# A change to a kernel

A Trainium2 kernel in raw Bass. Each change is traced through the code before it is run; then its result is given, and at the end why.

## The inputs

From the reference program:

~~~python
kernel_name = 'mk_xattn_ffn_d2_seqx_r8_df4a0a'
~~~

The reference program's inputs, by name, type and shape:

~~~text
x: float32 [64, 64, 128]
ctx_768: float32 [64, 64, 96]
mask_BxS_bf1: bool [64, 64]
mask_BxS2_bf1: bool [64, 64]
L0_xattn_Wq: float32 [128, 128]
L0_xattn_Wk: float32 [96, 128]
L0_xattn_Wv: float32 [96, 128]
L0_xattn_W_film_in: float32 [128, 256]
L0_xattn_b_film_in: float32 [256]
L0_xattn_W_film_out: float32 [128, 256]
L0_xattn_b_film_out: float32 [256]
L0_xattn_g_norm_in: float32 [128]
L0_xattn_b_norm_in: float32 [128]
L0_xattn_g_norm_out: float32 [128]
L0_xattn_b_norm_out: float32 [128]
L0_xattn_g_ffn: float32 [128]
L0_xattn_b_ffn: float32 [128]
L0_xattn_W1: float32 [128, 512]
L0_xattn_b1: float32 [512]
L0_xattn_W2: float32 [512, 128]
L0_xattn_b2: float32 [128]
L0_xattn_log_dt: float32 [128]
L0_xattn_A_re: float32 [128, 64]
L0_xattn_A_im: float32 [128, 64]
L0_xattn_C_re: float32 [128, 64]
L0_xattn_C_im: float32 [128, 64]
L0_xattn_D_skip: float32 [128]
L0_xattn_mod_gate: float32 []
L0_ffn_rw1: float32 [128, 512]
L0_ffn_rb1: float32 [512]
L0_ffn_rw2: float32 [512, 8]
L0_ffn_rb2: float32 [8]
L0_ffn_ew1: float32 [8, 128, 512]
L0_ffn_eb1: float32 [8, 512]
L0_ffn_ew2: float32 [8, 512, 128]
L0_ffn_eb2: float32 [8, 128]
L1_xattn_Wq: float32 [128, 128]
L1_xattn_bq: float32 [128]
L1_xattn_Wk: float32 [96, 128]
L1_xattn_bk: float32 [128]
L1_xattn_Wv: float32 [96, 128]
L1_xattn_bv: float32 [128]
L1_xattn_Wo: float32 [128, 128]
L1_xattn_bo: float32 [128]
L1_xattn_scale: float32 [1]
L1_ffn_Wg: float32 [8, 128]
L1_ffn_W1: float32 [8, 256, 128]
L1_ffn_b1: float32 [8, 256]
L1_ffn_A1: float32 [8, 16, 128]
L1_ffn_B1: float32 [8, 256, 16]
L1_ffn_W2: float32 [8, 128, 256]
L1_ffn_b2: float32 [8, 128]
L1_ffn_A2: float32 [8, 16, 256]
L1_ffn_B2: float32 [8, 128, 16]
L1_ffn_W3: float32 [8, 256, 128]
L1_ffn_b3: float32 [8, 256]
L1_ffn_A3: float32 [8, 16, 128]
L1_ffn_B3: float32 [8, 256, 16]
~~~

## The kernel

This version passes the check below. Parts that the changes do not touch are left out, as marked.

~~~python
from contextlib import ExitStack
import numpy as np
import concourse.bass as bass
from concourse import mybir
F32 = mybir.dt.float32
U8 = mybir.dt.uint8
I32 = mybir.dt.int32
U32 = mybir.dt.uint32
F32R = mybir.dt.float32r
ALU = mybir.AluOpType
ACT = mybir.ActivationFunctionType
AX = mybir.AxisListType
P = 128
B, T, D = 64, 64, 128
DC = 96
NT = B * T // P
TB = 4
NBLK = NT // TB
H0, DH0 = 4, 32
H1, DH1 = 16, 8
# ... lines 21 to 68 left out
class Chip:
    def __init__(self, nc, ctx):
        self.nc, self.ctx = nc, ctx
        self.own, self.before = [], []
# ... lines 73 to 76 left out
    def sem(self, name):
        self.own.append(self.nc.alloc_semaphore(name=name))
# ... lines 79 to 84 left out
        self.own, self.before = [], self.own
class Tile:
    def __init__(self, t, k, j, fixed):
        self.t, self.k, self.j, self.fixed = t, k, j, fixed
    def by(self, d):
        q = self.j + d
        return Tile(self.t + d, self.k + q // 2, q % 2, self.fixed)
    def real(self):
        return not self.fixed or 0 <= self.t < NT
# ... lines 94 to 101 left out
def march(slot, first, last):
    for t in range(first, last):
        slot(Tile(t, t // 2, t % 2, True))
def after(eng, sem, n):
    if not isinstance(n, int) or n > 0:
        eng.wait_ge(sem, n)
def wide(ap, shape):
    return ap.to_broadcast(shape)
# ... lines 110 to 132 left out
    pool.tensor_tensor(r, v, w["half"][:, 0:n], ALU.pow).then_inc(done, 1)
# ... lines 134 to 137 left out
def setup(nc, C, A, G):
    with ExitStack() as ctx:
# ... lines 140 to 166 left out
        with nc.Block() as block:
            @block.sync
            def _(sp):
                xv = A["x"].rearrange("(n b) t d -> (b t) n d", b=2)
                for k in range(4):
                    sp.dma_start(G.X[:, 8 * k:8 * k + 8, :], xv[:, 8 * k:8 * k + 8, :]).then_inc(x_loaded[k], 16)
# ... lines 173 to 194 left out
            def _(pool):
                pool.memset(G.ident[:], 0.0).then_inc(s["zero"], 1)
# ... lines 197 to 200 left out
                pool.affine_select(out=G.ident[:], in_=G.ident[:], compare_op=ALU.not_equal, fill=1.0,
                                   base=0, pattern=[[-1, P]], channel_multiplier=1).then_inc(s["ident"], 1)
                pool.affine_select(out=G.triu[:], in_=G.triu[:], compare_op=ALU.is_gt, fill=0.0,
                                   base=0, pattern=[[1, P]], channel_multiplier=-1).then_inc(s["ident"], 1)
                for e in range(NE):
                    pool.memset(G.iota8[:, e:e + 1], float(e - NE)).then_inc(s["ident"], 1)
                pool.memset(kpad[:, 0:T], 0.0).then_inc(s["ident"], 1)
                pool.memset(G.half[:], -0.5).then_inc(s["ident"], 1)
# ... lines 209 to 232 left out
            def _(pe):
                pe.wait_ge(s["ident"], 1)
                pe.wait_ge(s["vec"], 16 * len(VEC))
                pe.transpose(psv[:, 0:NVEC], vrow[:], G.ident[0:NVEC, 0:NVEC]).then_inc(s["vec_ps"], 1)
                pe.wait_ge(s["tmf"], 1)
                pe.transpose(pst[:, 0:NT], tmf[:], G.ident[0:NT, 0:NT]).then_inc(s["tm_ps"], 1)
                pe.wait_ge(s["wv"], 16)
                pe.transpose(psw[:, 0:DC], G.wv[:], G.ident[0:DC, 0:DC]).then_inc(s["wvt_ps"], 1)
# ... lines 241 to 244 left out
            def _(act):
# ... lines 246 to 258 left out
                act.activation(G.vec[:], psv[:, 0:NVEC], ACT.Copy).then_inc(s["vec_sb"], 1)
                act.wait_ge(s["vec_sb"], 1)
                at = VEC["L0_xattn_log_dt"][0]
                act.activation(G.dt[:], G.vec[:, at:at + 1], ACT.Exp).then_inc(s["exp"], 1)
                act.wait_ge(s["args"], 1)
                act.activation(kt[:, 3, :], kt[:, 0, :], ACT.Exp).then_inc(s["exp"], 1)
# ... lines 265 to 267 left out
                for t in range(NT):
                    act.activation(G.XT[:, t, :], G.X[:, t, :], ACT.Identity, scale=w["rstd"][:, t:t + 1],
                                   bias=shift[:, t:t + 1])
                act.wait_ge(s["tm_ps"], 1)
                act.activation(G.tmask[:], pst[:, 0:NT], ACT.Copy, scale=1.0 / H0).then_inc(s["vec_sb"], 1)
                act.wait_ge(s["wvt_ps"], 1)
                act.activation(wvt[:], psw[:, 0:DC], ACT.Copy).then_inc(s["wvt"], 1)
                act.wait_ge(s["fold_ps"], 1)
                act.activation(G.filmw[0:DC, :], psw[0:DC, :], ACT.Copy).then_inc(s["fold"], 1)
            @block.vector
            def _(dve):
# ... lines 279 to 289 left out
                dve.wait_ge(s["exp"], 1)
# ... lines 291 to 304 left out
                dve.wait_ge(s["exp"], 2)
# ... lines 306 to 350 left out
                dve.wait_ge(s["ident"], 11)
# ... lines 352 to 359 left out
def first_attention(nc, C, A, G):
    scale = 1.0 / float(np.sqrt(DH0).astype(np.float32))
    with ExitStack() as ctx:
        def two(name, shape):
            return [C.sb(f"{name}{j}", shape, ctx=ctx) for j in range(2)]
        cs, cb = two("cs", [P, DC]), two("cb", [P, DC])
        xf, cf = two("xf", [D, P]), two("cf", [DC, P])
        qt, kb = two("qt", [P, P]), two("kb", [P, 2, H0, T])
        sc, wk_, m8 = two("sc", [P, H0, T]), two("work", [P, H0, T]), two("m8", [P, H0, 4, 8])
        dd, ee, pr = two("dd", [P, H0, T]), two("ee", [P, H0, T]), two("pr", [P, H0, T])
# ... lines 370 to 383 left out
        with nc.Block() as block:
            @block.sync
            def _(sp):
                def rows(t):
                    return ctx_v[bass.ds(t * P, P), :]
                def slot(x):
# ... lines 390 to 398 left out
            def _(pool):
# ... lines 400 to 404 left out
                def slot(x):
# ... lines 406 to 417 left out
                    if a.real():
                        pool.wait_ge(s["turned_sb"], a.t + 1)
# ... lines 420 to 431 left out
            def _(pe):
                pe.wait_ge(s["zero"], 8)
                def slot(x):
                    turn, qk, score, attn, vec, film = (x.by(d) for d in (3, 2, 1, -1, -2, -3))
                    if turn.real():
# ... lines 437 to 440 left out
                        pe.transpose(psa[j][0:DC, P:2 * P], cs[j][:], G.ident[:]).then_inc(s["turned"], 1)
# ... lines 442 to 451 left out
                    if qk.real():
                        j = qk.j
                        pe.wait_ge(s["turned_sb"], qk.t + 1)
                        pe.matmul(psa[j][:, 256:384], G.wq[:], xf[j][:], start=True, stop=True)
                        pe.matmul(psa[j][:, 384:512], G.wk[:], cf[j][:], start=True, stop=True).then_inc(s["qk"], 1)
                    if score.real():
# ... lines 458 to 460 left out
                        for b2 in range(2):
                            mm = pe.matmul(pss[j][T * b2:T * b2 + T, 0:H0 * T], qt[j][:, T * b2:T * b2 + T],
                                           kb[j][:, b2, :, :], start=True, stop=True)
                        mm.then_inc(s["scores"], 1)
                    if attn.real():
                        pe.wait_ge(s["attn"], attn.t + 1)
                        after(pe, s["u_sb"], attn.t - 1)
                        pe.transpose(psb[attn.j][:, 0:P], at[attn.j][:], G.ident[:]).then_inc(s["attn_turned"], 1)
                march(slot, -3, NT + 3)
            @block.scalar
            def _(act):
                act.preload_act_table(ACT.Exp)
                copy = lambda out, in_: act.activation(out, in_, ACT.Copy)
                def slot(x):
                    turn, qk, attn, vec, film = (x.by(d) for d in (3, 2, -1, -2, -3))
                    if turn.real():
                        j = turn.j
                        act.wait_ge(s["turned"], turn.t + 1)
                        after(act, s["ctx_kept"], turn.t - 1)
                        copy(xf[j][:], psa[j][:, 0:P])
                        copy(cf[j][:], psa[j][0:DC, P:2 * P]).then_inc(s["turned_sb"], 1)
# ... lines 482 to 484 left out
                    if x.real():
                        act.wait_ge(s["diff"], x.t + 1)
                        act.activation(ee[x.j][:], dd[x.j][:], ACT.Exp, scale=scale).then_inc(s["exp"], 1)
# ... lines 488 to 508 left out
            def _(dve):
# ... lines 510 to 530 left out
                def slot(x):
                    t, j, p = x.t, x.j, x.by(-1)
                    if p.real():
                        dve.wait_ge(s["exp"], p.t + 1)
# ... lines 535 to 538 left out
                    if x.real():
                        dve.wait_ge(s["scores"], t + 1)
                        dve.tensor_tensor(sc[j][:], pss[j][:, 0:H0 * T].rearrange("p (h g) -> p h g", h=H0),
                                          wide(G.pen[:, t:t + 1, :], [P, H0, T]), ALU.add).then_inc(s["scores_sb"], 1)
# ... lines 543 to 548 left out
                    if p.real():
                        own.wait(summed)
                        inverse = own.did(dve.reciprocal(rs[p.j][:, 1, :], rs[p.j][:, 0, :]))
                    if x.real():
                        done = [replace(x, 0, sc[j], h, found) for h in range(2)]
                    if p.real():
                        own.wait(inverse)
# ... lines 556 to 564 left out
def convolution(nc, C, A, G):
    CH = 16
    NG = D // CH
    with ExitStack() as ctx:
# ... lines 569 to 576 left out
        with nc.Block() as block:
# ... lines 578 to 609 left out
            def _(pe):
# ... lines 611 to 617 left out
                with pe.Fori(0, NG // 2) as i:
                    for j in range(2):
# ... lines 620 to 622 left out
                        for c in range(CH):
                            mm = pe.matmul(psy[j][:, c, :], toe[j][:, c, :], G.XM[:, :, bass.ds(g * CH + c, 1)],
                                           start=True, stop=True)
                        mm.then_inc(s["y"], 1)
            @block.scalar
            def _(act):
                act.sem_inc(s["rev_sb"], 2)
                act.preload_act_table(ACT.Copy)
                with act.Fori(0, NBLK // 2) as i:
                    for j in range(2):
                        b = i * 2 + j
                        act.wait_ge(s["rev"], b + 1)
                        act.activation(G.XM[:, bass.ds(b * TB, TB), :], psr[j][:], ACT.Copy).then_inc(s["rev_sb"], 1)
# ... lines 636 to 645 left out
def fold_weights(C, A, G, ctx):
    NC = HE // P
    def two(name, shape):
        return [C.sb(f"fold_{name}{j}", shape, ctx=ctx) for j in range(2)]
# ... lines 650 to 671 left out
    def tensor(pe, e):
# ... lines 673 to 679 left out
        pe.transpose(psb2[0:R, 0:P], b2r[j][:], G.ident[:]).then_inc(s["bt"], 1)
# ... lines 681 to 687 left out
        for c in range(NC):
            o = psb2[:, c * D:(c + 1) * D]
            pe.matmul(o, w2r[j][:, c * P:(c + 1) * P], G.ident[:], start=True, stop=False)
            mm = pe.matmul(o, a2[j][:, c * P:(c + 1) * P], bt[j][:, 2 * NC, :], start=False, stop=True)
        mm.then_inc(s["w"], 1)
    def scalar(act, e):
# ... lines 694 to 696 left out
        act.activation(bt[j][:, 2 * NC, :], psb2[0:R, 0:P], ACT.Copy).then_inc(s["bt_sb"], 1)
        act.wait_ge(s["w"], e + 1)
        act.activation(G.w13[:, e, :, :, :].rearrange("d m c p -> d (m c p)"), psb[:], ACT.Copy)
        act.activation(G.w2[:, e, :, :].rearrange("p c d -> p (c d)"), psb2[:, 0:NC * D], ACT.Copy).then_inc(s["w_sb"], 1)
    return sync, tensor, scalar
def turn_rows(nc, C, A, G, tag, gather=False):
    with ExitStack() as ctx:
        def two(name, shape):
            return [C.sb(f"{tag}{name}{j}", shape, ctx=ctx) for j in range(2)]
# ... lines 706 to 712 left out
        s = {n: C.sem(tag + n) for n in ("sum0", "sum1", "var", "root", "xs", "turned", "turned_sb", "dve", "pool")}
# ... lines 714 to 717 left out
        with nc.Block() as block:
# ... lines 719 to 736 left out
            def _(dve):
                step = Steps(dve, s["dve"])
                def stats(b):
                    block_statistics(dve, step, G.X[:, b * TB:(b + 1) * TB, :], part(b)).then_inc(s["var"], 1)
                def give(b):
                    after(dve, s["turned"], b - 1)
                    normalise_block(dve, xs[b % 2], G.X[:, b * TB:(b + 1) * TB, :], part(b)).then_inc(s["xs"], 1)
# ... lines 744 to 764 left out
            def _(pe):
                for b in range(NBLK):
# ... lines 767 to 770 left out
                    for k in range(TB):
                        mm = pe.transpose(pst[b % 2][:, k * P:(k + 1) * P], xs[b % 2][:, k, :], G.ident[:])
                    mm.then_inc(s["turned"], 1)
            @block.scalar
            def _(act):
                act.preload_act_table(ACT.Copy)
                for b in range(NBLK):
                    if gather:
                        fold_scalar(act, b)
                    act.wait_ge(s["turned"], b + 1)
                    act.activation(G.XF[:, b * TB * P:(b + 1) * TB * P], pst[b % 2][:], ACT.Copy).then_inc(s["turned_sb"], 1)
# ... lines 782 to 809 left out
def first_mlp_and_router(nc, C, A, G, clear, load):
# ... lines 811 to 813 left out
    with ExitStack() as ctx:
        def two(name, shape):
            return [C.sb(f"{name}{j}", shape, ctx=ctx) for j in range(2)]
# ... lines 817 to 836 left out
        s = {n: C.sem("mlp_" + n) for n in (
            "weights", "xs", "turned", "xf", "y", "y_taken", "biased", "xn", "turned1", "xf1", "logits",
            "d", "exp", "sel", "pos", "dve", "pool", "spare", "zeros", "cleared")}
# ... lines 840 to 843 left out
        with nc.Block() as block:
# ... lines 845 to 860 left out
            def _(pool):
# ... lines 862 to 866 left out
                for t in range(-2, NBLK + 1):
# ... lines 868 to 871 left out
                    if blk(t + 2):
                        rows = slice((t + 2) * TB, (t + 3) * TB)
                        pool.wait_ge(s["xs"], t + 3)
                        pool.tensor_tensor(G.XT[:, rows, :], G.XT[:, rows, :], wide(b2[:].unsqueeze(1), [P, TB, D]), ALU.add)
                        pool.tensor_tensor(G.X[:, rows, :], G.X[:, rows, :], wide(bout[:].unsqueeze(1), [P, TB, D]), ALU.add).then_inc(s["biased"], 1)
            @block.tensor
            def _(pe):
                pe.wait_ge(s["weights"], 8 * 16)
                for t in range(-1, NBLK + 3):
                    if blk(t + 1):
# ... lines 882 to 885 left out
                        for k in range(TB):
                            mm = pe.transpose(pst[:, k * P:(k + 1) * P], xs[j][:, k, :], G.ident[:])
                        mm.then_inc(s["turned"], 1)
# ... lines 889 to 893 left out
                    if blk(t - 3):
                        b = t - 3
                        for c in range(NH):
                            pe.wait_ge(r_sb[c], b + 1)
                            for k in range(TB):
                                mm = pe.matmul(psl[:, 0, b * TB + k, :], rs[b % 2][:, c, k * P:(k + 1) * P], rw2[:, c, :],
                                               start=(c == 0 and k == 0), stop=(c == NH - 1), skip_group_check=True)
                        mm.then_inc(s["logits"], 1)
                    if blk(t - 2):
# ... lines 903 to 905 left out
                        for k in range(TB):
                            mm = pe.transpose(pst[:, k * P:(k + 1) * P], G.XT[:, b * TB + k, :], G.ident[:])
                        mm.then_inc(s["turned1"], 1)
                    if blk(t):
                        after(pe, s["y_taken"], t - 1)
                        for c in range(NH):
                            pe.wait_ge(h_sb[c], t + 1)
                            for k in range(TB):
                                mm = pe.matmul(psy[t % 2][:, k, :], hs[t % 2][:, c, k * P:(k + 1) * P], w2[:, c, :],
                                               start=(c == 0 and k == 0), stop=(c == NH - 1), skip_group_check=True)
                        mm.then_inc(s["y"], 1)
# ... lines 917 to 926 left out
            def _(act):
                act.preload_act_table(ACT.Gelu)
                for t in range(-1, NBLK + 2):
                    if blk(t + 1):
                        act.wait_ge(s["turned"], t + 2)
                        act.activation(xf[(t + 1) % 2][:], pst[:], ACT.Identity, scale=G.vec[:, gv:gv + 1],
                                       bias=G.vec[:, bv:bv + 1]).then_inc(s["xf"], 1)
                    if blk(t):
                        for c in range(NH):
                            act.wait_ge(h_ps[c], t + 1)
                            act.activation(hs[t % 2][:, c, :], psh[c][:], ACT.Gelu, bias=G.vec[:, b1 + c:b1 + c + 1]).then_inc(h_sb[c], 1)
                    if blk(t - 2):
# ... lines 939 to 941 left out
                        for c in range(NH):
                            act.wait_ge(r_ps[c], b + 1)
                            act.activation(rs[b % 2][:, c, :], psh[c][:], ACT.Relu, bias=G.vec[:, rb1 + c:rb1 + c + 1]).then_inc(r_sb[c], 1)
                act.wait_ge(s["d"], 1)
                act.activation(w["d"][:], w["d"][:], ACT.Exp).then_inc(s["exp"], 1)
            @block.vector
            def _(dve):
                step = Steps(dve, s["dve"])
                dve.wait_ge(s["weights"], 8 * 16)
                for t in range(-2, NBLK + 2):
                    close, last = t - 1, t - 2
                    if blk(last):
                        x, xt = (m[:, last * TB:(last + 1) * TB, :] for m in (G.X, G.XT))
# ... lines 955 to 968 left out
                    if blk(t + 2):
                        dve.wait_ge(root[0], b + 1)
                        after(dve, s["turned"], b - 1)
                        normalise_block(dve, xs[b % 2], x, st[0]).then_inc(s["xs"], 1)
                    if blk(close):
                        x = G.X[:, close * TB:(close + 1) * TB, :]
                        dve.wait_ge(root[1], close + 1)
                        step.then(normalise_block(dve, nb, xt, st[1]))
                        step.then(dve.tensor_tensor(nb[:], nb[:], wide(gout[:].unsqueeze(1), [P, TB, D]), ALU.mult))
# ... lines 978 to 981 left out
                step.then(dve.tensor_tensor(lg[:], psl[:, 0, :, :], wide(rb2[:].unsqueeze(1), [P, NT, NE]), ALU.add))
# ... lines 983 to 994 left out
                dve.wait_ge(s["exp"], 1)
# ... lines 996 to 1002 left out
                step.then(dve.tensor_tensor(sel[:], psl[:, 1, :, :], wide(base[:].unsqueeze(1), [P, NT, NE]), ALU.add))
                slot, keep = w["m"][:, 0, :], w["m"][:, 1, :]
                for k in range(2):
                    oh = w["oh"][k]
                    step.then(dve.tensor_tensor(lg[:], oh[:], sel[:], ALU.mult))
                    step.then(dve.tensor_reduce(slot, lg[:], AX.X, ALU.add))
                    step.then(dve.tensor_tensor(lg[:], oh[:], w["e"][:], ALU.mult))
                    step.then(dve.tensor_reduce(keep, lg[:], AX.X, ALU.add))
                    step.did(dve.tensor_tensor(G.prob[:, k, :], w["p"][:, k, :], keep, ALU.mult))
                    step.then(dve.tensor_tensor(slot, slot, keep, ALU.mult))
                    step.did(dve.tensor_copy(G.slot_out[:, k, :], slot))
                    step.then(dve.tensor_tensor(keep, spare[:, k, :], keep, ALU.mult))
                    step.then(dve.tensor_tensor(keep, spare[:, k, :], keep, ALU.subtract))
                    step.then(dve.tensor_tensor(slot, slot, keep, ALU.add))
                    step.then(dve.tensor_copy(G.slot_in[:, k, :], slot))
# ... lines 1018 to 1030 left out
def add_gated_biases(nc, C, G, tag, memory, beside=None):
    with ExitStack() as ctx:
# ... lines 1033 to 1036 left out
        s = {n: C.sem(tag + n) for n in ("gs", "turned", "turned_sb", "y", "x")}
        with nc.Block() as block:
# ... lines 1039 to 1043 left out
            def _(pe):
                pe.wait_ge(s["gs"], 1)
                for half in range(2):
                    for k in range(NBLK // 2):
                        b = half * (NBLK // 2) + k
                        mm = pe.transpose(pst[half][:, k, :], gs[:, b, :, :].rearrange("p k e -> p (k e)"), G.ident[:])
                    mm.then_inc(s["turned"], 1)
                for b in range(NBLK):
                    pe.wait_ge(s["turned_sb"], b // (NBLK // 2) + 1)
# ... lines 1053 to 1055 left out
            def _(act):
                for half in range(2):
                    act.wait_ge(s["turned"], half + 1)
                    act.activation(gt[:, half * NBLK // 2:(half + 1) * NBLK // 2, :], pst[half][:], ACT.Copy).then_inc(s["turned_sb"], 1)
            @block.vector
            def _(dve):
                dve.tensor_copy(gs[:, :, :, 0:NE], G.gate[:].rearrange("p (b k) e -> p b k e", k=TB)).then_inc(s["gs"], 1)
                for b in range(NBLK):
                    dve.wait_ge(s["y"], b + 1)
                    rows = G.X[:, b * TB:(b + 1) * TB, :]
# ... lines 1066 to 1075 left out
def first_experts(nc, C, A, G):
    eb1 = VEC["L0_ffn_eb1"][0]
    S = CAP // P
    with ExitStack() as ctx:
# ... lines 1080 to 1088 left out
        s = {n: C.sem("ex_" + n) for n in ("turned", "turned_sb", "y", "y_sb")}
# ... lines 1090 to 1096 left out
        with nc.Block() as block:
# ... lines 1098 to 1115 left out
            def _(pe):
                def turn(e):
                    pe.wait_ge(rows[e % 2], (e // 2 + 1) * 16)
                    after(pe, s["turned_sb"], e)
                    for k in range(S):
                        mm = pe.transpose(pst[:, k * P:(k + 1) * P], xr[e % 2][:, k, :], G.ident[:])
                    mm.then_inc(s["turned"], 1)
                turn(0)
                for e in range(NE):
                    j = e % 2
                    pe.wait_ge(loaded[j], (e // 2 + 1) * 32)
                    pe.wait_ge(s["turned_sb"], e + 1)
# ... lines 1128 to 1133 left out
                    for c in range(4):
                        pe.wait_ge(h_sb[c], e + 1)
                        for k in range(S):
                            mm = pe.matmul(psy[j][:, k, :], hs[j][:, c, k * P:(k + 1) * P], w2[j][:, c, :],
                                           start=(c == 0 and k == 0), stop=(c == 3), skip_group_check=True)
                    mm.then_inc(s["y"], 1)
            @block.scalar
            def _(act):
                act.preload_act_table(ACT.Relu)
                for e in range(NE):
                    after(act, s["y"], e - 1)
                    for c in range(4):
                        act.wait_ge(h_ps[c], e + 1)
                        v = eb1 + 4 * e + c
                        act.activation(hs[e % 2][:, c, :], psh[c][:], ACT.Relu, bias=G.vec[:, v:v + 1]).then_inc(h_sb[c], 1)
            @block.vector
            def _(dve):
                def keep_rows(e):
                    dve.wait_ge(s["y"], e + 1)
                    after(dve, kept[e % 2], e // 2 * 16)
                    dve.tensor_copy(ys[e % 2][:], psy[e % 2][:]).then_inc(s["y_sb"], 1)
                for e in range(NE):
                    dve.wait_ge(s["turned"], e + 1)
                    dve.tensor_copy(xt[e % 2][:], pst[:]).then_inc(s["turned_sb"], 1)
                    if e > 0:
                        keep_rows(e - 1)
                keep_rows(NE - 1)
def second_attention(nc, C, A, G):
    bqi, bki, bvi = (VEC["L1_xattn_" + n][0] for n in ("bq", "bk", "bv"))
    HG = 4
    NP = H1 // 2
    with ExitStack() as ctx:
        def two(name, shape):
            return [C.sb(f"a1_{name}{j}", shape, ctx=ctx) for j in range(2)]
        wq, wk, wv, wo = (C.sb("a1_w" + n, [k, D], ctx=ctx) for n, k in (("q", D), ("k", DC), ("v", DC), ("o", D)))
        bo = C.sb("a1_bo", [P, D], ctx=ctx)
        cst = C.sb("a1_const", [P, D], ctx=ctx)
        sca = C.sb("a1_scale", [P, 1], ctx=ctx)
        bqs = C.sb("a1_bqs", [P, 1], ctx=ctx)
        m4 = C.sb("a1_m4", [P, HG], ctx=ctx)
        bk4 = C.sb("a1_bk4", [P, HG], ctx=ctx)
        vb = two("vb", [P, 2 * NP * 32])
# ... lines 1176 to 1189 stand in the diff
                           [[whole.ap[0][0], T], [64, NP], [48, 2], [1, DH1]])
        with nc.Block() as block:
            @block.sync
            def _(sp):
                for dst, name in ((wq, "Wq"), (wk, "Wk"), (wv, "Wv"), (wo, "Wo")):
                    sp.dma_start(dst[:], A["L1_xattn_" + name]).then_inc(s["weights"], 16)
                sp.dma_start(bo[:], A["L1_xattn_bo"].partition_broadcast(P)).then_inc(s["weights"], 16)
                sp.dma_start(sca[:], A["L1_xattn_scale"].partition_broadcast(P)).then_inc(s["weights"], 16)
            @block.gpsimd
            def _(pool):
                step = Steps(pool, s["pool"])
                step.then(pool.memset(m4[:], 1.0))
                for g in range(4):
                    rows = m4[32 * g:32 * g + 32, :]
                    step.then(pool.affine_select(out=rows, in_=rows, compare_op=ALU.is_ge, fill=0.0,
                                                 base=0, pattern=[[-DH1, HG]], channel_multiplier=1))
                    step.then(pool.affine_select(out=rows, in_=rows, compare_op=ALU.is_ge, fill=0.0,
                                                 base=DH1 - 1, pattern=[[DH1, HG]], channel_multiplier=-1))
                pool.sem_inc(s["zero"], 1)
                for j in range(2):
                    step.then(pool.memset(vb[j][:], 0.0))
# ... lines 1211 to 1217 stand in the diff
                        k = kr[a.j][:].rearrange("p (b k) -> p b k", b=2)
                        for h in range(HG):
                            m = pool.tensor_scalar(kb[a.j][:, :, h, :], k, m4[:, h:h + 1], bk4[:, h:h + 1], ALU.mult, ALU.add)
                            if h < HG - 1:
                                step.then(m)
                        m.then_inc(s["kb"], 1)
                        pool.wait_ge(s["kb"], a.t + 1)
                    if x.real():
                        if x.t == 0:
                            pool.wait_ge(s["const"], 1)
# ... lines 1228 to 1234 stand in the diff
                pe.matmul(pso[:, 384:512], wide(G.vec[:, bvi:bvi + 1], [P, P]), wo[:], start=True, stop=True).then_inc(s["const_ps"], 1)
                def slot(x):
                    a, g, c, d = x.by(3), x.by(1), x.by(-1), x.by(-2)
                    if g.real():
                        pe.wait_ge(s["q_sb"], g.t + 1)
                        pe.wait_ge(s["kb"], g.t + 1)
                        after(pe, s["centred"], 2 * g.t)
                        for half in range(2):
                            for b in range(2):
                                for h in range(2):
                                    rows = slice(64 * half + 32 * h, 64 * half + 32 * h + 32)
# ... lines 1246 to 1269 stand in the diff
                        after(pe, s["rt_sb"], c.t)
                        if a.real():
                            tok = slice(a.t * P, a.t * P + P)
                            mm = pe.matmul(psx[:, 0:P], wq[:], G.XF[:, tok], start=True, stop=True)
                            mm = pe.matmul(psx[:, P:2 * P], wk[:], G.ctxT[:, tok], start=True, stop=True)
                        if g.real():
                            heads = wv[:].rearrange("c (k o d) -> c o k d", o=2, d=DH1)
                            for b in range(2):
                                for odd in range(2):
                                    mm = pe.matmul(psx[T * odd:T * odd + T, 256 + T * b:256 + T * b + T],
                                                   G.ctxT[:, g.t * P + T * b:g.t * P + T * b + T], heads[:, odd],
                                                   start=True, stop=True)
                        if c.real():
# ... lines 1283 to 1288 stand in the diff
                            after(pe, s["turned_sb"], 2 * x.t + half - 1)
                            for k in range(4):
                                h = 8 * half + 2 * k
                                mm = pe.transpose(psp[half][:, k, :], pp[x.j][:, h:h + 2, :].rearrange("p h k -> p (h k)"), G.ident[:])
                            mm.then_inc(s["turned"], 1)
                march(slot, -3, NT + 2)
            @block.scalar
            def _(act):
                act.preload_act_table(ACT.Exp)
# ... lines 1298 to 1328 stand in the diff
                            act.wait_ge(s["turned"], 2 * x.t + half + 1)
                            act.activation(pt[x.j][:, 4 * half:4 * half + 4, :], psp[half][:], ACT.Copy).then_inc(s["turned_sb"], 1)
                march(slot, -3, NT + 1)
            @block.vector
            def _(dve):
                dve.wait_ge(s["weights"], 96)
                dve.wait_ge(s["zero"], 1)
                dve.tensor_scalar(bqs[:], G.vec[:, bqi:bqi + 1], sca[:, 0:1], None, ALU.mult)
                dve.tensor_scalar(bk4[:], m4[:], G.vec[:, bki:bki + 1], None, ALU.mult).then_inc(s["ready"], 1)
                dve.wait_ge(s["const_ps"], 1)
                dve.tensor_tensor(cst[:], bo[:], pso[:, 384:512], ALU.add).then_inc(s["const"], 1)
                def slot(x):
                    g, c, d = x.by(1), x.by(-1), x.by(-2)
                    def scores(half):
                        return pss[half][:, :, 0:HG * T].rearrange("p g (h k) -> p g h k", h=HG)
                    def largest(half):
                        m = mx[g.j][:, 8 * half:8 * half + 8].rearrange("p (g h) -> p g h", g=2)
                        dve.wait_ge(s["scores"], 2 * g.t + half + 1)
                        dve.tensor_reduce(m, scores(half), AX.X, ALU.max).then_inc(s["max"], 1)
                    def centre(half):
                        heads = slice(8 * half, 8 * half + 8)
                        m = mx[g.j][:, heads].rearrange("p (g h) -> p g h", g=2)
                        out = dd[g.j][:, heads, :].rearrange("p (g h) k -> p g h k", g=2)
                        dve.wait_ge(s["max"], 2 * g.t + half + 1)
                        after(dve, s["exp"], 2 * (g.t - 2) + half + 1)
                        dve.tensor_tensor(out, scores(half), wide(m.unsqueeze(3), [P, 2, HG, T]),
                                          ALU.subtract).then_inc(s["centred"], 1)
                    if g.real():
# ... lines 1357 to 1379 stand in the diff
        wg = C.sb("g1_wg", [NE, D], ctx=ctx)
        wgt = C.sb("g1_wgt", [D, NE], ctx=ctx)
        lg = C.sb("g1_lg", [P, NT, NE], ctx=ctx)
        w = routing_memory(C, ctx, "g1_", G)
        psw = C.ps("g1_psw", [P, NE], ctx)
        psl = C.ps("g1_psl", [P, NT, NE], ctx)
        s = {n: C.sem("g1_" + n) for n in ("wg", "wg_ps", "wg_sb", "logits", "d", "exp", "dve")}
        with nc.Block() as block:
            @block.sync
            def _(sp):
                sp.dma_start(wg[:], A["L1_ffn_Wg"]).then_inc(s["wg"], 16)
                load(sp)
            @block.gpsimd
            def _(pool):
                clear(pool)
            @block.tensor
            def _(pe):
                pe.wait_ge(s["wg"], 16)
                pe.transpose(psw[:], wg[:], G.ident[0:NE, 0:NE]).then_inc(s["wg_ps"], 1)
                pe.wait_ge(s["wg_sb"], 1)
                for t in range(NT):
                    mm = pe.matmul(psl[:, t, :], G.XF[:, t * P:(t + 1) * P], wgt[:], start=True, stop=True)
                mm.then_inc(s["logits"], 1)
            @block.scalar
            def _(act):
                act.preload_act_table(ACT.Exp)
                act.wait_ge(s["wg_ps"], 1)
                act.activation(wgt[:], psw[:], ACT.Copy).then_inc(s["wg_sb"], 1)
                act.wait_ge(s["d"], 1)
                act.activation(w["d"][:], w["d"][:], ACT.Exp).then_inc(s["exp"], 1)
            @block.vector
            def _(dve):
# ... lines 1412 to 1416 left out
                dve.wait_ge(s["exp"], 1)
                weigh(dve, step, w)
def second_experts(nc, C, A, G):
    b1i, b3i = VEC["L1_ffn_b1"][0], VEC["L1_ffn_b3"][0]
    NC = HE // P
    with ExitStack() as ctx:
        def two(name, shape, dt=F32):
            return [C.sb(f"e1_{name}{j}", shape, dt, ctx=ctx) for j in range(2)]
        wh, wl = (two(n, [D, 2, NC, P], F32R) for n in ("wh", "wl"))
        XH, XL = C.sb("e1_XH", [D, B * T], F32R, ctx=ctx), C.sb("e1_XL", [D, B * T], F32R, ctx=ctx)
        sg = two("sg", [P, NC, TB * P])
        hh = two("hh", [P, NC, TB * P])
# ... lines 1429 to 1434 left out
        with nc.Block() as block:
            def experts(eng, slot, cut=None):
                if cut:
                    cut(0)
                for e in range(NE):
                    for b in range(2):
                        slot(e, b, e * NBLK + b, b % 2)
                    if cut and e + 1 < NE:
                        cut(e + 1)
                    with eng.Fori(0, (NBLK - 2) // 2) as i:
                        for j in range(2):
                            slot(e, i * 2 + (2 + j), i * 2 + (e * NBLK + 2 + j), j)
            @block.sync
            def _(sp):
                ov = G.out.rearrange("(n b) t d -> (b t) n d", b=2)
                for b in range(NBLK):
                    rows = slice(b * TB, (b + 1) * TB)
                    sp.wait_ge(s["y_sum"], (NE - 1) * NBLK + b + 1)
                    sp.dma_start(ov[:, rows, :], G.X[:, rows, :]).then_inc(s["stored"], 16)
                sp.wait_ge(s["stored"], NBLK * 16)
            @block.tensor
            def _(pe):
                def product(e, n, j):
                    after(pe, s["y_sum"], n - 1)
                    for c in range(NC):
                        pe.wait_ge(hh_sb[c], n + 1)
                        for k in range(TB):
                            mm = pe.matmul(psy[j][:, k, :], hh[j][:, c, k * P:(k + 1) * P], G.w2[:, e, c, :],
                                           start=(c == 0 and k == 0), stop=(c == NC - 1), skip_group_check=True)
                    mm.then_inc(s["y"], 1)
                def slot(e, b, n, j):
# ... lines 1466 to 1481 left out
                experts(pe, slot)
                product(NE - 1, NE * NBLK - 1, 1)
            @block.scalar
            def _(act):
                act.preload_act_table(ACT.Silu)
                def slot(e, b, n, j):
                    for c in range(NC):
                        k = b1i + NC * e + c
                        act.wait_ge(h_ps[0][c], n + 1)
                        act.activation(sg[j][:, c, :], psh[0][c][:], ACT.Silu, bias=G.vec[:, k:k + 1]).then_inc(silu[c], 1)
                experts(act, slot)
            @block.gpsimd
            def _(pool):
                for b in range(NBLK):
                    t = slice(b * TB * P, (b + 1) * TB * P)
# ... lines 1497 to 1502 left out
            def _(dve):
                def cut(e):
                    dve.tensor_copy(wh[e % 2][:], G.w13[:, e, :, :, :]).then_inc(s["w_high"], 1)
                def take(e, b, n, j):
# ... lines 1507 to 1509 left out
                    for k in range(TB):
                        row = G.X[:, bass.ds(b * TB + k, 1), :].rearrange("p a d -> p (a d)")
# ... lines 1512 to 1514 left out
                def slot(e, b, n, j):
# ... lines 1516 to 1526 left out
                for b in range(NBLK):
                    t = slice(b * TB * P, (b + 1) * TB * P)
                    dve.tensor_copy(XH[:, t], G.XF[:, t]).then_inc(s["x_high"], 1)
                experts(dve, slot, cut)
# ... lines 1531 to 1533 left out
def program(nc, A, out, last=99):
    with ExitStack() as ctx:
# ... lines 1536 to 1540 left out
        G.X = C.sb("X", [P, NT, D])
        G.XT = C.sb("XT", [P, NT, D])
        G.ctxT = C.sb("ctxT", [DC, B * T])
        G.ident = C.sb("ident", [P, P])
# ... lines 1545 to 1553 left out
        G.half = C.sb("minus_half", [P, NT])
# ... lines 1555 to 1621 left out
~~~

## The check

Each version is built for the chip and then run in the instruction-level simulator with its race detector on. The run must end, and the outputs must be finite and agree with the reference within bounds. A version can fail by a data race, a semaphore race, a deadlock, NaN or inf, wrong values, a read of memory that it has not written, or a refusal by the build. The simulator fills memory that was never written with NaN and refuses most reads of bytes that still belong to an earlier tile.

## Change 1, to the kernel above

~~~diff
--- before.py
+++ after.py
@@ -1176,14 +1176,14 @@
         qt, kr, kb = two("qt", [P, P]), two("kr", [P, P]), two("kb", [P, 2, HG, T])
         mx, dd, pp = two("mx", [P, H1]), two("dd", [P, H1, T]), two("pp", [P, H1, T])
         pt = two("pt", [P, NP, P])
-        sm, rc, rt, of = two("sm", [P, H1]), two("rc", [P, H1, DH1]), two("rt", [P, P]), two("of", [P, P])
+        sm, ri, rc, rt, of = two("sm", [P, H1]), two("ri", [P, H1]), two("rc", [P, H1, DH1]), two("rt", [P, P]), two("of", [P, P])
         psx = C.ps("a1_psx", [P, 512], ctx)
         pss = [C.ps(f"a1_pss{h}", [P, 2, 512], ctx) for h in range(2)]
         psp = [C.ps(f"a1_psp{h}", [P, 4, P], ctx) for h in range(2)]
         pso = C.ps("a1_pso", [P, 512], ctx)
         s = {n: C.sem("a1_" + n) for n in (
             "weights", "ready", "const_ps", "const", "zero", "qkv", "v_sb", "q_sb", "k_sb", "kb",
-            "scores", "max", "centred", "exp", "sums", "turned", "turned_sb", "rc", "rt_sb", "o", "of", "y", "xc", "x", "pool")}
+            "scores", "max", "centred", "exp", "sums", "turned", "turned_sb", "inverse", "rc", "rt_sb", "o", "of", "y", "xc", "x", "pool")}
         def vb_rows(j, odd):
             whole = vb[j][:]
             return bass.AP(whole.tensor, whole.offset + T * odd * whole.ap[0][0] + DH1 * odd,
@@ -1211,7 +1211,12 @@
                 pool.sem_inc(s["zero"], 1)
                 pool.wait_ge(s["ready"], 1)
                 def slot(x):
-                    a = x.by(3)
+                    a, c = x.by(3), x.by(-1)
+                    if c.real():
+                        pool.wait_ge(s["inverse"], c.t + 1)
+                        after(pool, s["qkv"], x.t + 2)
+                        pool.tensor_copy(rc[c.j][:], wide(ri[c.j][:].unsqueeze(2), [P, H1, DH1])).then_inc(s["rc"], 1)
+                        pool.wait_ge(s["rc"], c.t + 1)
                     if a.real():
                         pool.wait_ge(s["k_sb"], a.t + 1)
                         after(pool, s["scores"], 2 * (a.t - 1))
@@ -1228,7 +1233,7 @@
                         row = G.X[:, x.t, :]
                         pool.tensor_tensor(row, row, cst[:], ALU.add).then_inc(s["xc"], 1)
                         pool.wait_ge(s["xc"], x.t + 1)
-                march(slot, -3, NT)
+                march(slot, -3, NT + 1)
             @block.tensor
             def _(pe):
                 pe.wait_ge(s["weights"], 96)
@@ -1246,24 +1251,6 @@
                                     mm = pe.matmul(pss[half][T * b:T * b + T, h, 0:HG * T], qt[g.j][rows, T * b:T * b + T],
                                                    kb[g.j][rows, b, :, :], start=True, stop=True)
                             mm.then_inc(s["scores"], 1)
-                    if c.real():
-                        pe.wait_ge(s["turned_sb"], 2 * c.t + 2)
-                        pe.wait_ge(s["v_sb"], c.t + 1)
-                        if c.t == 0:
-                            pe.wait_ge(s["const"], 1)
-                        after(pe, s["of"], c.t)
-                        after(pe, s["x"], c.t - 1)
-                        for b in range(2):
-                            for odd in range(2):
-                                for i in range(4):
-                                    k = 2 * i + odd
-                                    mm = pe.matmul(pso[32 * i:32 * i + 32, T * b:T * b + T],
-                                                   vb[c.j][:, 32 * (NP * b + k):32 * (NP * b + k) + 32],
-                                                   pt[c.j][:, k, T * b:T * b + T], start=odd == 0, stop=odd == 1)
-                        mm.then_inc(s["o"], 1)
-                    if d.real():
-                        pe.wait_ge(s["of"], d.t + 1)
-                        pe.matmul(pso[:, P:2 * P], of[d.j][:], wo[:], start=True, stop=True).then_inc(s["y"], 1)
                     if a.real() or g.real() or c.real():
                         after(pe, s["q_sb"], min(a.t, NT))
                         after(pe, s["v_sb"], min(g.t, NT))
@@ -1283,6 +1270,24 @@
                             pe.wait_ge(s["rc"], c.t + 1)
                             mm = pe.transpose(psx[:, 384:512], rc[c.j][:].rearrange("p h d -> p (h d)"), G.ident[:])
                         mm.then_inc(s["qkv"], 1)
+                    if c.real():
+                        pe.wait_ge(s["turned_sb"], 2 * c.t + 2)
+                        pe.wait_ge(s["v_sb"], c.t + 1)
+                        if c.t == 0:
+                            pe.wait_ge(s["const"], 1)
+                        after(pe, s["of"], c.t)
+                        after(pe, s["x"], c.t - 1)
+                        for b in range(2):
+                            for odd in range(2):
+                                for i in range(4):
+                                    k = 2 * i + odd
+                                    mm = pe.matmul(pso[32 * i:32 * i + 32, T * b:T * b + T],
+                                                   vb[c.j][:, 32 * (NP * b + k):32 * (NP * b + k) + 32],
+                                                   pt[c.j][:, k, T * b:T * b + T], start=odd == 0, stop=odd == 1)
+                        mm.then_inc(s["o"], 1)
+                    if d.real():
+                        pe.wait_ge(s["of"], d.t + 1)
+                        pe.matmul(pso[:, P:2 * P], of[d.j][:], wo[:], start=True, stop=True).then_inc(s["y"], 1)
                     if x.real():
                         for half in range(2):
                             pe.wait_ge(s["exp"], 2 * x.t + half + 1)
@@ -1298,31 +1303,33 @@
                 act.wait_ge(s["ready"], 1)
                 act.wait_ge(s["zero"], 2)
                 ident = ACT.Identity
+                def exp(g, half):
+                    if g.real():
+                        after(act, s["sums"], g.t - 1)
+                        act.wait_ge(s["centred"], 2 * g.t + half + 1)
+                        after(act, s["turned"], 2 * (g.t - 2) + half + 1)
+                        h = slice(8 * half, 8 * half + 8)
+                        act.activation(pp[g.j][:, h, :], dd[g.j][:, h, :], ACT.Exp).then_inc(s["exp"], 1)
                 def slot(x):
                     a, g, c = x.by(3), x.by(1), x.by(-1)
-                    if g.real():
-                        after(act, s["sums"], g.t - 1)
-                        for half in range(2):
-                            act.wait_ge(s["centred"], 2 * g.t + half + 1)
-                            after(act, s["turned"], 2 * (g.t - 2) + half + 1)
-                            h = slice(8 * half, 8 * half + 8)
-                            act.activation(pp[g.j][:, h, :], dd[g.j][:, h, :], ACT.Exp).then_inc(s["exp"], 1)
+                    exp(g, 0)
                     if a.real() or g.real() or c.real():
                         act.wait_ge(s["qkv"], x.t + 4)
                     if c.real():
                         after(act, s["of"], c.t - 1)
                         act.activation(rt[c.j][:], psx[:, 384:512], ACT.Copy).then_inc(s["rt_sb"], 1)
+                    if a.real():
+                        after(act, s["scores"], 2 * (a.t - 1))
+                        after(act, s["kb"], a.t - 1)
+                        act.activation(kr[a.j][:], psx[:, P:2 * P], ACT.Copy).then_inc(s["k_sb"], 1)
+                        act.activation(qt[a.j][:], psx[:, 0:P], ident, scale=sca[:, 0:1], bias=bqs[:, 0:1]).then_inc(s["q_sb"], 1)
                     if g.real():
                         after(act, s["o"], g.t - 1)
                         for odd in range(2):
                             v = psx[T * odd:T * odd + T, 256:384].rearrange("p (k c d) -> p k c d", c=2, d=DH1)
                             m = act.activation(vb_rows(g.j, odd), v, ACT.Copy)
                         m.then_inc(s["v_sb"], 1)
-                    if a.real():
-                        after(act, s["scores"], 2 * (a.t - 1))
-                        after(act, s["kb"], a.t - 1)
-                        act.activation(kr[a.j][:], psx[:, P:2 * P], ACT.Copy).then_inc(s["k_sb"], 1)
-                        act.activation(qt[a.j][:], psx[:, 0:P], ident, scale=sca[:, 0:1], bias=bqs[:, 0:1]).then_inc(s["q_sb"], 1)
+                    exp(g, 1)
                     if x.real():
                         after(act, s["o"], x.t - 1)
                         for half in range(2):
@@ -1357,23 +1364,23 @@
                         for half in range(2):
                             largest(half)
                             centre(half)
+                    if x.real():
+                        dve.wait_ge(s["exp"], 2 * x.t + 2)
+                        dve.tensor_reduce(sm[x.j][:], pp[x.j][:], AX.X, ALU.add).then_inc(s["sums"], 1)
+                    if c.real():
+                        dve.wait_ge(s["o"], c.t + 1)
+                        dve.wait_ge(s["rt_sb"], c.t + 1)
+                        after(dve, s["y"], c.t)
+                        dve.tensor_tensor(of[c.j][:], pso[:, 0:P], rt[c.j][:], ALU.mult).then_inc(s["of"], 1)
                     if d.real():
                         row = G.X[:, d.t, :]
                         dve.wait_ge(s["xc"], d.t + 1)
                         dve.wait_ge(s["y"], d.t + 1)
                         dve.tensor_tensor(row, row, pso[:, P:2 * P], ALU.add).then_inc(s["x"], 1)
                     if x.real():
-                        dve.wait_ge(s["exp"], 2 * x.t + 2)
-                        dve.tensor_reduce(sm[x.j][:], pp[x.j][:], AX.X, ALU.add).then_inc(s["sums"], 1)
-                    if c.real():
-                        dve.wait_ge(s["o"], c.t + 1)
-                        dve.wait_ge(s["rt_sb"], c.t + 1)
-                        after(dve, s["y"], c.t - 1)
-                        dve.tensor_tensor(of[c.j][:], pso[:, 0:P], rt[c.j][:], ALU.mult).then_inc(s["of"], 1)
-                    if x.real():
                         dve.wait_ge(s["sums"], x.t + 1)
-                        after(dve, s["qkv"], x.t + 3)
-                        dve.reciprocal(rc[x.j][:], wide(sm[x.j][:].unsqueeze(2), [P, H1, DH1])).then_inc(s["rc"], 1)
+                        after(dve, s["rc"], x.t - 1)
+                        dve.reciprocal(ri[x.j][:], sm[x.j][:]).then_inc(s["inverse"], 1)
                 march(slot, -1, NT + 2)
 def second_router(nc, C, A, G, clear, load):
     with ExitStack() as ctx:
~~~

### Trace

1. The diff, in order.
   - Allocation: adds `ri` ([P,16], two) and semaphore `inverse`.
   - Pool: `slot` gains a `c = x.by(-1)` block that waits `inverse`, copies broadcast `ri` into `rc` and increments `rc`. The march ends at NT+1.
   - PE: the `c` block (o matmuls into `pso[:,0:128]`) and the `d` block (y into `pso[:,128:256]`) move from before the `psx` group to after it.
   - ACT: exp is split, with half 0 first and half 1 after the copies; k/q now precede v.
   - DVE: the sum moves before `of`, and `of` before `d`. The `of` wait on `y` becomes `c.t`. Reciprocal writes `ri`.

2. Indices: slot x has a=x+3, g=x+1, c=x-1, d=x-2, and NT=32. The old Pool march was -3..31; it is now -3..32, so c reaches 31 at x=32. DVE marches -1..33, PE -3..33, ACT -3..32. Each covers c=31 at 32, and d=31 falls at 33 on PE and DVE. Counts: `inverse` gets 32, `rc` 32.

3. Do the names `ri` and `rc` have writers before their reads? DVE at x writes `ri[x.j]` after `wait_ge(sums, x.t+1)` and increments `inverse` to x+1. Pool at slot x+1 has c=x and waits `inverse` >= x+1. Pool then writes all [P,16,8] of `rc[c.j]`, and PE waits `rc` >= c+1 before its transpose. Every byte has a writer.

4. Does `ri` reuse have an order? DVE's write for x overwrites `ri` of x-2. `after(dve, rc, x.t-1)` requires x-1 copies, which includes tile x-2. Closed.

5. Does `rc` reuse have an order? Pool's copy for c overwrites c-2, whose reader is PE's transpose in slot c-1 = x-2. `qkv` increments once per slot from x=-3, so slot s gives s+4, and slot x-2 gives x+2. The wait is `after(pool, qkv, x.t+2)`, which matches. The write/write pair on Pool is ordered by `wait_ge(rc, c.t+1)`.

6. Operands: Pool's `tensor_copy` reads SBUF `ri` and writes SBUF `rc`, with no PSUM. `ri` [P,16] unsqueezed and broadcast to [P,16,8] is a zero-step read on a source. The order (h,d) matches the transpose's flattening, as the old reciprocal did. `ri` adds 128 bytes for two tiles.

7. Pool neighbours: the new block precedes the kb block. Slot x waits `inverse` x (c+1) and then computes kb for a=x+3. Is there a cycle? Inverse for tile x-1 needs sums(x-1), made in DVE slot x-1, which needs exp 2x. Those are exps for g=x-1, in ACT slot x-2.

8. The PE ring, slot x=5: c=4, g=6, a=8, d=3.
   - g waits `q_sb` >= 7 (ACT slot 3, a=6), `kb` >= 7 (Pool slot 3) and `centred` >= 12 (DVE slot 4, g=5).
   - The `psx` group waits `q_sb` >= 8 (ACT slot 4), `v_sb` >= 6 (ACT slot 4, g=5), `rt_sb` >= 4 (ACT slot 4) and `rc` >= 5 (Pool slot 5).
   - c waits `turned_sb` >= 10 (ACT slot 4, x=4), `v_sb` >= 5, `of` >= 4 (DVE slot 4, c=3) and `x` >= 3 (DVE d=2, slot 4).
   - d waits `of` >= 4 (DVE slot 4).
   - Then `exp` >= 11 and 12: g=5, ACT slot 4.
   Everything is from slot 4 except `rc`, from Pool slot 5.

9. Pool slot 5: `inverse` >= 5 is from DVE slot 4, and `qkv` >= 7 is PE slot 3. The kb part for a=8 waits `k_sb` >= 9, which is ACT slot 5, and `scores` >= 14, which is PE slot 5 (g=6 gives 14). This follows the rc copy. PE slot 5's scores come before its `rc` wait, so there is no ring. Then the x block waits `const` at 0 and updates `G.X[:,5]`.

10. ACT slot 5: exp(g=6, half 0) waits `sums` >= 5 (DVE slot 4), `centred` >= 13 (DVE slot 5) and `turned` >= 9 (PE slot 4). Then `qkv` >= 9 is PE slot 5. k waits `scores` >= 14 and `kb` >= 7; v waits `o` >= 5. `o` is PE slot 5's c block, c=4, which stands after `qkv` on PE; its waits are slot 4 things. Fine. Half 1 waits `centred` >= 14 and `turned` >= 10 (PE slot 4). The last block waits `o` >= 4 and `turned` 11, 12 from PE slot 5, which need `exp` from ACT slot 4.

11. DVE slot 5: largest(0) waits `scores` >= 13 (PE slot 5). centre(0) waits `exp` >= 2*(6-2)+0+1 = 9, from ACT slot 3. Then sum x=5 waits `exp` >= 12 (ACT slot 4). `of` for c=4 waits `o` >= 5 (PE slot 5), `rt_sb` >= 5 (ACT slot 5) and `y` >= 4. `y` of d=3 is PE slot 5, whose `of` >= 4 is DVE slot 4. So it clears. d=3 waits `xc` >= 4 and `y` >= 4. Reciprocal waits `sums` >= 6 and `rc` >= 4 (Pool slot 4). PE slot 5 needs nothing later from DVE slot 5 before `y`.

12. Does ACT slot 5's `rt` need anything circular? `rt_sb` follows `qkv` >= 9, so PE slot 5 must reach its group, which needs Pool slot 5's copy, which needs DVE slot 4's reciprocal. DVE slot 4's reciprocal follows its `of` for c=3, which waits `rt_sb` >= 4 at ACT slot 4 and `o` >= 4 at PE slot 4. Earlier slots only.

13. First trips. PE slot -3 has a=0 only: `qkv`=1. ACT -3 waits 1 and emits k and q. At slot -1, g=0: PE waits `q_sb` >= 1 and `kb` >= 1. For ACT -1, exp(g=0,0) waits `centred` 1 from DVE -1, which needs `scores` 1 from PE -1. At slot 0 there is no c; PE transposes `pp`. At slot 1, c=0: `rc` >= 1 comes from Pool 1, with `inverse` 1 from DVE 0. `const` needs `const_ps`, given before the march.

14. Last trips. x=32: PE waits `q_sb` >= min(35,32)=32 and `v_sb` >= 32 (g=33 clipped); `qkv` reaches 36. ACT 32 waits 36. At x=33 PE has neither a, g nor c, so only d=31: `of` >= 32 from DVE 32. DVE 32 `of` waits `y` >= 31, from PE 32 d=30. At x=33, `y` >= 32. Good.

15. `pso` banks: `pso` [P,512] is one 2 KiB bank, holding o, y and the constant. Skill page "PSUM" states that two engines at once on a bank and quadrant collide, reads included. PE's y for d=3 in slot 5 follows its o for c=4. Could DVE read `pso[:,0:P]` for c=4 after `o` >= 5 while PE writes y for d=3? The changed `after(dve, y, c.t)` waits `y` >= 4, which is d=3. So both writes of slot 5 are complete before DVE reads. PE's next `pso` write, slot 6 c=5, waits `of` >= 5 and `x` >= 4; both DVE reads of slot 5 are covered. At c=31: `y` >= 31, and slot 33's d write waits `of` >= 32. The `x` read of d=30 in DVE slot 32 is beside PE slot 33's y for d=31, which waits only `of` >= 32.

16. That last pair needs a closer look. DVE slot 32 now runs `of` (c=31) first, then the d=30 block: reads `pso[:,128:256]` and increments `x` to 31. PE slot 33 has c=32, not real, so its `after(pe, x, c.t-1)` is skipped. It executes only `pe.wait_ge(s["of"], 32)` and then the matmul onto `pso[:,128:256]`. `of`=32 can be incremented before DVE's d=30 read is even issued. In the old order d=30 stood before `of` on DVE, so `of` >= 32 stood behind the read of y(30). Now nothing does.

17. Could another PE wait carry that order? After slot 32's d matmul, PE slot 32 has x=32 not real; slot 33 has a, g, x and c all not real. Only the `of` wait remains. In steady slots, c's `x` wait is enough: slot 6's c block waits `x` >= 4, meaning d=3 read in DVE slot 5, before y(4) overwrites. Only the tail lacks it. So y(31) can overwrite the bank while DVE reads y(30): write after read on the same bytes, unordered, and a bank collision.

18. `psx` bank: ACT is its only reader. PE slot 6 waits `q_sb` >= 8+1=9, `v_sb` >= 7 and `rt_sb` >= 5: the v copy moved last, but each of the three reads has its own wait. In slot 33 no write occurs. Closed by those three lines.

19. `pss` and `pp`: PE's scores for g=6 wait `centred` >= 12, covering DVE's reads for tile 5. `pp[g.j]` rewriting waits `sums` >= g-1 and `turned` per half. `dd` reuse waits per-half `exp`. `sm` reuse: DVE's reduce for x overwrites x-2, read by the reciprocal of x-2. An explicit tie exists: slot x-1's Pool copy waits `inverse` x-1, PE's transpose waits `rc`, and ACT's `rt_sb` sits behind `qkv`. For DVE sum x, `exp` >= 2x+2 comes from ACT slot x-1, half 1 after `qkv` >= x+3, which is PE slot x-1 behind `rc` >= x-1. So it is ordered.

20. `of` reuse: `of[c.j]` for c overwrites c-2, read by y(c-2); the wait `y` >= c covers it. `rt` reuse is covered by `of` >= c-1. `vb` reuse for g waits `o` >= g-1. `kr` reuse for a waits `kb` >= a-1. `G.X` rows: d waits `xc`.

21. Weighing: no ring, no unwritten read and no illegal operand was found. The single opening is in the last trip: PE's y(31) waits for `of` 32 only, while DVE's addition of y(30) now follows `of` 32 on its queue. The race detector is expected to see the matmul write and the DVE read of `pso[:,128:256]` without an order. Forecast: data race.

Verdict before the run: it fails with a data race (chance of passing: 5 in 100).

### Result

The version failed with a data race.

~~~text
PsumBankConflict: PSUM bank conflict (core 0): PE WRITE(a1_pso) and the earlier DVE READ(a1_pso) both use PSUM bank 7, partitions 0-31, and nothing orders them: the earlier instruction is DVE instruction #2296 and engine PE is only synchronized with DVE instructions through #2295.
Prior Instruction I-12570 : DVE TensorTensor wait:S[a1_y]>=31 out=[dt.float32@X_set+3840:[[4096, 128], [1, 128]]] in=[dt.float32@X_set+3840:[[4096, 128], [1, 128]], dt.float32@a1_pso_set+128:[[512, 128], [1, 128]]] op=AluOpType.add  update:S[a1_x]++1
Current Instruction I-11141 :  PE Matmult wait:S[a1_of]>=32 out=[dt.float32@a1_pso_set+128:[[512, 128], [1, 128]]] in=[dt.float32@a1_wo_set:[[128, 128], [1, 128]], dt.float32@a1_of1_set:[[128, 128], [1, 128]]] start_tensor_calc=True stop_tensor_calc=True tile_size=(128, 128) tile_position=(0, 0)  update:S[a1_y]++1
~~~

## Trying a fix

Steps 16 and 17 found this fault. The message's PE matmul, waiting only `a1_of` >= 32, is y(31); DVE instruction #2296, waiting `a1_y` >= 31, reads y(30) and raises `a1_x`. The repair must give PE's `d` block its own wait for `x` >= `d.t`.

~~~diff
--- before.py
+++ after.py
@@ -1288,4 +1288,5 @@
                     if d.real():
                         pe.wait_ge(s["of"], d.t + 1)
+                        after(pe, s["x"], d.t)
                         pe.matmul(pso[:, P:2 * P], of[d.j][:], wo[:], start=True, stop=True).then_inc(s["y"], 1)
                     if x.real():
~~~

In slot 33 PE now waits `x` >= 31, which the DVE addition of y(30) raises on completion. That addition needs `y` >= 31 from PE slot 32, so no ring forms. In earlier slots the count equals the `c` block's `c.t - 1`, so nothing new is waited for. No space or total changes. The remaining risk is a second fault hidden behind this last-trip conflict, and the other reuses appear to be ordered. Chance of passing: 94 in 100.

The patched version passed the check.

The run confirms the added wait in the simulator; the patched version was not run on a chip. The patch cures the fault and keeps the whole change. In slots 2 to 32 `d.t` equals `c.t - 1`, so the wait asks for nothing new there; only slot 33 gains an order. The try's "must" is too strict: putting DVE's `d` block back before `of` would also order the pair, but it would take back that part of the change. No other printed place needs the same mend.

## Why change 1 failed

The Trainium skill's page "PSUM" decides: two engines on one bank and quadrant must be ordered, and a collision there gives wrong data on trn2. Here the bytes are also the same, so on a chip the addition of y(30) could read wrong values (not run). Before the change the last trip had no `x` wait either, but DVE read `pso[:, P:2 * P]` ahead of making `of`, so the `of` wait carried the order.

The trace in hindsight. The forecast was right. Steps 16 and 17 decided it.

Step 1, "the sum moves before `of`", is false: the sum already stood before `of`. What moved is that both now precede the `d` read.

Step 8, "Everything is from slot 4 except `rc`", is false and contradicts its own list: `q_sb` >= 7 and `kb` >= 7 come from slot 3, as does `v_sb` >= 5 (g.t = 4). Step 10's "its waits are slot 4 things" is false in the same way, because the `c` block's `v_sb` >= 5 comes from slot 3. Earlier slots close no ring, so the conclusions stand.

Step 18, "each of the three reads has its own wait", is false: ACT reads `psx` in four roles (rt, k, q, v), v as two instructions. PE has waits for `rt_sb`, `q_sb` and `v_sb`; the k copy and the first v copy are covered only by later ACT instructions in its FIFO queue.

The patched version's pass settles, for the simulator, the doubts about rings, `ri`, `rc` and `sm`. Steps 16 and 17 did not rest on left-out lines.

To carry over. When a consumer engine's reads of a reused buffer or PSUM bank are reordered, check in every slot, the pipeline's first and last ones included, which semaphore still orders the next write, since a wait inside a stage that is no longer real is skipped.
